# Reordering of the second attention layer's step on ACT, PE, DVE and Pool around the routing work and the overlapped expert tiles

A Trainium2 kernel in raw Bass, reviewed for correctness before it was run.

## The reference

~~~python
import numpy as np
import jax
import jax.numpy as jnp
def _softmax(x, axis=-1):
    return jax.nn.softmax(x, axis=axis)
def _gelu(x):
    return jax.nn.gelu(x, approximate=True)
def _silu(x):
    return jax.nn.silu(x)
def _sigmoid(x):
    return jax.nn.sigmoid(x)
def _layernorm(x, axis=-1, eps=1e-05):
    m = jnp.mean(x, axis=axis, keepdims=True)
    v = jnp.var(x, axis=axis, keepdims=True)
    return (x - m) / jnp.sqrt(v + eps)
def _scatter_add(tgt, idx, src, axis=0):
    return tgt.at[idx].add(src)
def _segment_sum(src, seg, n):
    return jax.ops.segment_sum(src, seg, n)
kernel_name = 'mk_hybrid_d1_jaxref_r8_485be2'
def setup_inputs(seed: int=0):
    np.random.seed(seed)
    _w = jnp.asarray
    def _L0_attn_a_setup():
        import jax, jax.numpy as jnp
        import numpy as np
        import math
        N_HEADS = 8
        def _head_dirs():
            t = np.array([[(i >> 2 & 1) * 2 - 1, (i >> 1 & 1) * 2 - 1, (i & 1) * 2 - 1] for i in range(8)], dtype=np.float32)
            return jnp.asarray(t / np.sqrt(3.0, dtype=np.float32))
        key = jax.random.key(seed)
        k1, k2, k3, k4 = jax.random.split(key, 4)
        B, T, C = (2, 256, 128)
        x = jax.random.normal(k1, (B, T, C), dtype=jnp.float32)
        w_qkv = jax.random.normal(k2, (C, 3 * C), dtype=jnp.float32) * (1.0 / math.sqrt(C))
        w_out = jax.random.normal(k3, (C, C), dtype=jnp.float32) * (1.0 / math.sqrt(C))
        head_scales = jax.random.normal(k4, (N_HEADS,), dtype=jnp.float32) * 0.1
        return {'x': x, 'w_qkv': w_qkv, 'w_out': w_out, 'head_scales': head_scales}
    _L0_attn_a_in = _L0_attn_a_setup()
    def _L0_attn_b_setup():
        import jax, jax.numpy as jnp
        import numpy as np
        NUM_HEADS = 16
        key = jax.random.key(seed)
        kx, kq, kk, kv = jax.random.split(key, 4)
        N, S, D = (2, 512, 128)
        scale = 1.0 / np.sqrt(D)
        x = jax.random.normal(kx, (N, S, D), dtype=jnp.float32)
        Wq = jax.random.normal(kq, (D, D), dtype=jnp.float32) * scale
        Wk = jax.random.normal(kk, (D, D), dtype=jnp.float32) * scale
        Wv = jax.random.normal(kv, (D, D), dtype=jnp.float32) * scale
        return {'x': x, 'Wq': Wq, 'Wk': Wk, 'Wv': Wv}
    _L0_attn_b_in = _L0_attn_b_setup()
    def _L0_ffn_setup():
        import jax, jax.numpy as jnp
        import numpy as np
        B, S, D, F, E = (2, 256, 128, 512, 8)
        LN_EPS = 1e-05
        def _layer_norm(x, gamma, beta):
            mu = jnp.mean(x, axis=-1, keepdims=True)
            var = jnp.mean(jnp.square(x - mu), axis=-1, keepdims=True)
            return (x - mu) * jax.lax.rsqrt(var + LN_EPS) * gamma + beta
        key = jax.random.key(seed)
        ks = jax.random.split(key, 8)
        def xavier(k, shape):
            fan_in, fan_out = (shape[-1], shape[-2])
            a = jnp.sqrt(6.0 / (fan_in + fan_out))
            return jax.random.uniform(k, shape, jnp.float32, -a, a)
        return {'tgt': jax.random.normal(ks[0], (B, S, D), jnp.float32), 'Wr': xavier(ks[1], (E, D)), 'br': jnp.zeros((E,), jnp.float32), 'W1': xavier(ks[2], (E, F, D)), 'b1': jnp.zeros((E, F), jnp.float32), 'W2': xavier(ks[3], (E, D, F)), 'b2': jnp.zeros((E, D), jnp.float32), 'gamma': jnp.ones((D,), jnp.float32), 'beta': jnp.zeros((D,), jnp.float32)}
    _L0_ffn_in = _L0_ffn_setup()
    _d = {'L0_attn_a_x': _L0_attn_a_in['x'], 'L0_attn_a_w_qkv': _L0_attn_a_in['w_qkv'], 'L0_attn_a_w_out': _L0_attn_a_in['w_out'], 'L0_attn_a_head_scales': _L0_attn_a_in['head_scales'], 'L0_attn_b_Wq': _L0_attn_b_in['Wq'], 'L0_attn_b_Wk': _L0_attn_b_in['Wk'], 'L0_attn_b_Wv': _L0_attn_b_in['Wv'], 'L0_ffn_Wr': _L0_ffn_in['Wr'], 'L0_ffn_br': _L0_ffn_in['br'], 'L0_ffn_W1': _L0_ffn_in['W1'], 'L0_ffn_b1': _L0_ffn_in['b1'], 'L0_ffn_W2': _L0_ffn_in['W2'], 'L0_ffn_b2': _L0_ffn_in['b2'], 'L0_ffn_gamma': _L0_ffn_in['gamma'], 'L0_ffn_beta': _L0_ffn_in['beta']}
    _x0 = _d['L0_attn_a_x']
    _d['L0_attn_a_x'] = jax.random.normal(jax.random.fold_in(jax.random.key(seed), 1), (16, 256, 128), dtype=_x0.dtype)
    del _x0
    return _d
def reference(L0_attn_a_x, L0_attn_a_w_qkv, L0_attn_a_w_out, L0_attn_a_head_scales, L0_attn_b_Wq, L0_attn_b_Wk, L0_attn_b_Wv, L0_ffn_Wr, L0_ffn_br, L0_ffn_W1, L0_ffn_b1, L0_ffn_W2, L0_ffn_b2, L0_ffn_gamma, L0_ffn_beta):
    def _L0_attn_a_ref(x, w_qkv, w_out, head_scales):
        import jax, jax.numpy as jnp
        import numpy as np
        import math
        N_HEADS = 8
        def _head_dirs():
            t = np.array([[(i >> 2 & 1) * 2 - 1, (i >> 1 & 1) * 2 - 1, (i & 1) * 2 - 1] for i in range(8)], dtype=np.float32)
            return jnp.asarray(t / np.sqrt(3.0, dtype=np.float32))
        B, T, C = x.shape
        H = N_HEADS
        hd = C // H
        scale = 1.0 / math.sqrt(hd)
        dirs = _head_dirs()
        qkv = (x @ w_qkv).reshape(B, T, 3, H, hd)
        q = jnp.transpose(qkv[:, :, 0], (0, 2, 1, 3))
        k = jnp.transpose(qkv[:, :, 1], (0, 2, 1, 3))
        v = jnp.transpose(qkv[:, :, 2], (0, 2, 1, 3))
        scores = jnp.einsum('bhqd,bhkd->bhqk', q, k) * scale
        causal = jnp.tril(jnp.ones((T, T), dtype=bool))
        scores = jnp.where(causal[None, None], scores, -jnp.inf)
        q_proj = jnp.einsum('bhtd,hd->bht', q[..., :3], dirs)
        k_proj = jnp.einsum('bhtd,hd->bht', k[..., :3], dirs)
        geo = q_proj[..., :, None] * k_proj[..., None, :]
        scores = scores + head_scales[None, :, None, None] * geo
        attn = jax.nn.softmax(scores, axis=-1)
        out = jnp.einsum('bhqk,bhkd->bqhd', attn, v).reshape(B, T, C)
        return out @ w_out
    def _L0_attn_b_ref(x, Wq, Wk, Wv):
        import jax, jax.numpy as jnp
        import numpy as np
        NUM_HEADS = 16
        N, S, D = x.shape
        H = NUM_HEADS
        hd = D // H
        q = (x @ Wq.T).reshape(N, S, H, hd).transpose(0, 2, 1, 3)
        k = (x @ Wk.T).reshape(N, S, H, hd).transpose(0, 2, 1, 3)
        v = (x @ Wv.T).reshape(N, S, H, hd).transpose(0, 2, 1, 3)
        energy = jnp.einsum('nhqd,nhkd->nhqk', q, k)
        attn = jax.nn.softmax(energy / jnp.sqrt(jnp.float32(hd)), axis=3)
        out = jnp.einsum('nhql,nhld->nhqd', attn, v)
        return out.transpose(0, 2, 1, 3).reshape(N, S, D)
    def _L0_ffn_ref(tgt, Wr, br, W1, b1, W2, b2, gamma, beta):
        import jax, jax.numpy as jnp
        import numpy as np
        B, S, D, F, E = (2, 256, 128, 512, 8)
        LN_EPS = 1e-05
        def _layer_norm(x, gamma, beta):
            mu = jnp.mean(x, axis=-1, keepdims=True)
            var = jnp.mean(jnp.square(x - mu), axis=-1, keepdims=True)
            return (x - mu) * jax.lax.rsqrt(var + LN_EPS) * gamma + beta
        logits = jnp.einsum('bsd,ed->bse', tgt, Wr) + br
        top_v, top_i = jax.lax.top_k(logits, 2)
        top_w = jax.nn.softmax(top_v, axis=-1)
        n_exp = logits.shape[-1]
        router_w = jnp.sum(jax.nn.one_hot(top_i, n_exp, dtype=top_w.dtype) * top_w[..., None], axis=-2)
        h = jnp.einsum('bsd,efd->bsef', tgt, W1) + b1
        h = jax.nn.relu(h)
        o = jnp.einsum('bsef,edf->bsed', h, W2) + b2
        tgt2 = jnp.einsum('bsed,bse->bsd', o, router_w)
        return _layer_norm(tgt + tgt2, gamma, beta)
    x = L0_attn_a_x
    x = x + _L0_attn_a_ref(_layernorm(x, axis=-1), L0_attn_a_w_qkv, L0_attn_a_w_out, L0_attn_a_head_scales)
    x = x + _L0_ffn_ref(_layernorm(x, axis=-1), L0_ffn_Wr, L0_ffn_br, L0_ffn_W1, L0_ffn_b1, L0_ffn_W2, L0_ffn_b2, L0_ffn_gamma, L0_ffn_beta)
    x = x + _L0_attn_b_ref(_layernorm(x, axis=-1), L0_attn_b_Wq, L0_attn_b_Wk, L0_attn_b_Wv)
    x = x + _L0_ffn_ref(_layernorm(x, axis=-1), L0_ffn_Wr, L0_ffn_br, L0_ffn_W1, L0_ffn_b1, L0_ffn_W2, L0_ffn_b2, L0_ffn_gamma, L0_ffn_beta)
    return x
_drawn_inputs = setup_inputs
def setup_inputs(seed=0):
    import zlib
    import numpy as np
    out = dict(_drawn_inputs(seed))
    spreads = {'L0_ffn_br': (0.0, 0.1),
     'L0_ffn_b1': (0.0, 0.1),
     'L0_ffn_b2': (0.0, 0.1),
     'L0_ffn_gamma': (1.0, 0.2),
     'L0_ffn_beta': (0.0, 0.1)}
    factors = {}
    for name, (base, spread) in spreads.items():
        noise = np.random.default_rng([zlib.crc32(name.encode()), seed]).standard_normal(out[name].shape)
        drawn = base * np.exp(spread * noise) if base else spread * noise
        out[name] = jnp.asarray(drawn.astype(out[name].dtype))
    for name, factor in factors.items():
        out[name] = (out[name] * factor).astype(out[name].dtype)
    return out
~~~

## The kernel before

This version passed the check below.

Parts that the change does not touch are left out, as marked.

~~~python
from contextlib import ExitStack
import numpy as np
import concourse.bass as bass
from concourse import mybir
F32 = mybir.dt.float32
BF16 = mybir.dt.bfloat16
I32 = mybir.dt.int32
U32 = mybir.dt.uint32
ACT = mybir.ActivationFunctionType
ALU = mybir.AluOpType
AX = mybir.AxisListType
P = 128
B = 16
T = 256
QC = T // P
NT = B * QC
F = 512
FC = F // P
E = 8
TILE = 256
NJ = (2 * B * T + E * (TILE - 1)) // TILE
SLOTS = 3
CNT = 2 * E + NJ + E + 3
WCOLS = F + FC * P + FC + P
EPS = 1e-5
MASKED = -1.0e30
PIPE = 8
RING = 3
REGION = B * T + TILE
SPARE = NJ - 2 * B * T // TILE
TABLE_AT = 20
TAIL = 22
EARLY = 14
LEVELS = B * T // TILE
FAR = 1000.0
assert EARLY <= (2 * T * (TABLE_AT - 8) - E * (TILE - 1) + TILE - 1) // TILE and LEVELS * E == P
ROW = P + 4
LC = 4
LAST_CHUNKS = NT // LC
PAIRS = 2 * B * T
COMBINE, NORM, PROJECT, STACK, MAXIMA, EXPS, LAST = range(7)
OUTPUT, ROUTE, SEND = (7, 6), (8, 7), (9, 8)
STAGES = 10
FIRST = 3
STAGES_OF = (PIPE + 1, PIPE + 1)
assert NJ % SLOTS == 0
BANK = [dict(mxT=0, oT=1, lnT=0, tT=0, qk=1, lg=0, v=0, onT=0, pr=0, rank=0),
        dict(mxT=0, lnT=0, v=0, qk=1, tT=0, lg=0, oT=0, oT2=1, rank=1)]
LAYERS = [
# ... lines 50 to 70 left out
class Waiting:
    def __init__(self, engine, semaphore):
        self.engine, self.semaphore = engine, semaphore
    def wait_ge(self, name, n, apart=False):
        if isinstance(n, At):
            assert n.c >= 1, (name, n.a, n.c)
            n = val(n)
            if apart:
                n = self.engine.to_reg(n)
                self.engine.wait_ge(self.semaphore("consts_made"), 1)
            self.engine.wait_ge(self.semaphore(name), n)
        elif n > 0:
            self.engine.wait_ge(self.semaphore(name), n)
# ... lines 84 to 94 left out
def build(nc, x_in, w_a, w_o, wq_t, w_b, hs_in, wr, br, wall, gamma, beta, consts, counts, id_in, pads, out):
    with ExitStack() as ctx:
        def sb(name, shape, dt=F32):
            return ctx.enter_context(nc.sbuf_tensor(name, shape, dt))
        def pb(name):
            return ctx.enter_context(nc.psum_tensor(name, [P, 512], F32))
        scr = [nc.dram_tensor(f"scr{i}", (2, 3, P, T), BF16).ap() for i in range(RING)]
        xs = nc.dram_tensor("xs", (E * REGION + SPARE * TILE, ROW), F32).ap()
        ys = nc.dram_tensor("ys", (PAIRS + (E + SPARE) * TILE, P), F32).ap()
# ... lines 104 to 195 left out
        def s_(name):
            if name not in sems:
                sems[name] = ctx.enter_context(nc.semaphore(name))
            return sems[name]
        for name in """consts_in x_in proj_in weights_in consts_made geo_made filled vaug_zero wq_ps wq_made ones_set spare_in
            c_add c_norm c_gam c_bet c_x
            n_stats1 n_stats n_eps n_rstd n_bias ln_ready lnT_ps lnT_sb qk_ps part1 less1 part2 less2 part3 v_ps v_sb
            max_ps max_read mxT_ps m_hi m_lo exp_ps exp_done av_done o_sb oT_ps rden_done on_done onT_ps onT_sb
            pr_ps x_ready t_stats1 t_stats t_eps t_rstd t_bias t_ready tT_ps tT_sb lg_ps lg_done mx8_done ix8_done
            diff e_done oh_done ohb_done den_done w0_done w1_done rank_ps place_done rank_read pick_done
            index_done id_done chain chosen_made table_ps tiles_known pad_known pads_in xT_ps xT_sb idw_done h_ps h_act h_dve y_ps
# ... lines 207 to 234 left out
        def attention_steps(eng, li, step, tiles_done):
            early = 1 - li
            def one(s, m, on_):
                s = s + early
                def more(*turns):
                    if isinstance(s, int) and TAIL <= s < TAIL + len(turns):
                        tiles_done(turns[s - TAIL])
                step(s, m + early, [k + early for k in on_], more)
# ... lines 243 to 251 left out
        CN, LN, TN = 0, 1, 2
# ... lines 253 to 279 left out
        def sp_results(sp, b, slot):
            sp.wait_ge("c_add", b + 1 - RING, apart=True)
            for k in range(2):
                src = ys[ds(b * T + k * B * T, T), :].rearrange("(c p) d -> p c d", p=P)
                nc.sync.dma_start(yg[:, slot, k, :, :], src).then_inc(s_(f"y_in{slot}"), 16)
        def pool_sum(pool, b, slot):
            pool.wait_ge(f"y_in{slot}", nth(b, slot, 0) * 32)
            pool.wait_ge("c_x", b + 1 - RING)
# ... lines 288 to 295 left out
        def early(li, s, on_):
            return li and COMBINE in on_ and MAXIMA not in on_
        def scale(eng, ops, b, slot):
            eng.wait_ge("c_norm", b + 1)
# ... lines 300 to 313 left out
        def both_norms(li, b, V, on_):
            which = ([CN] if COMBINE in on_ and li else []) + ([LN] if NORM in on_ else [])
            return which and slice(which[0], which[-1] + 1), V[0] if li else V[1]
        def misc(li, name, n, rows=P, at=0):
            return pX[BANK[li][name]][0:rows, at:at + n]
        def act_attention(act, li, tiles_done):
            L = LAYERS[li]
            H, hd, G, NB = L["H"], L["hd"], L["groups"], L["banks"]
            e0, g0, o0 = counts_of(li)
            OUT, RTE = OUTPUT[li], ROUTE[li]
            def step(s, m, on_, more):
                b, sl, V = names(li, s, m)
                def exp(st, g, k):
                    if st not in on_:
                        return
# ... lines 329 to 361 left out
                        act.wait_ge("lnT_ps", V[2])
                        act.wait_ge("v_ps", V[2] - RING)
                        nc.scalar.copy(lnT[:, sl[2], :], misc(li, "lnT", T)).then_inc(s_("lnT_sb"), 1)
                def experts_input():
                    if RTE in on_:
                        act.wait_ge("id_done", V[RTE] - 2)
                        act_normalise(act, lambda c: tile_of(x, b[RTE], c), lambda c: row[:, sl[RTE], c, 0, 0:P],
                                      TN, "t", V[RTE], sl[RTE]).then_inc(s_("t_ready"), 1)
                def input_columns():
                    if RTE in on_:
                        act.wait_ge("tT_ps", V[RTE])
                        nc.scalar.copy(tT[:, sl[RTE], :], misc(li, "tT", T)).then_inc(s_("tT_sb"), 1)
                def norm():
                    if NORM in on_:
                        act.wait_ge("lnT_ps", V[1] - RING)
                        act_normalise(act, lambda c: tile_of(x, b[1], c), lambda c: ln[:, sl[1], c, :], LN, "n",
                                      V[1], sl[0]).then_inc(s_("ln_ready"), 1)
                def choice():
                    if RTE in on_:
                        act.wait_ge("diff", V[RTE])
                        nc.scalar.activation(dv[:, sl[RTE], 1, :], dv[:, sl[RTE], 0, :], ACT.Exp)\
                            .then_inc(s_("e_done"), 1)
                if li == 0:
                    exp(LAST, 1, 0)
                    experts_input()
                    more(1, 1)
                    exp(LAST, 1, 1)
                    exp(LAST, 1, 2)
                    ln_columns()
                    results(LAST, 0)
                    exp(EXPS, 0, 0)
                    input_columns()
                    more(2, 0)
                    part(0)
                    exp(EXPS, 0, 1)
                    values()
                    if OUT in on_:
                        act.wait_ge("onT_ps", V[OUT])
                        nc.scalar.copy(onT[:, sl[OUT], :], misc(li, "onT", T)).then_inc(s_("onT_sb"), 1)
                    more(1, 2)
                    part(1)
                    exp(EXPS, 0, 2)
                    results(LAST, 1)
                    part(2)
                    norm()
                    choice()
                    more(1, 0)
                else:
                    more(1)
                    results(LAST, 0)
                    exp(LAST, 3, 0)
                    exp(LAST, 3, 1)
                    ln_columns()
                    exp(LAST, 3, 2)
                    exp(LAST, 3, 3)
                    exp(EXPS, 0, 0)
                    part(0)
                    exp(EXPS, 0, 1)
                    values()
                    experts_input()
                    more(1)
                    exp(EXPS, 0, 2)
                    part(1)
                    exp(EXPS, 0, 3)
                    input_columns()
                    more(2)
                    results(LAST, 1)
                    exp(EXPS, 1, 0)
                    exp(EXPS, 1, 1)
                    part(2)
                    exp(EXPS, 1, 2)
                    exp(EXPS, 1, 3)
                    exp(EXPS, 2, 0)
                    choice()
                    exp(EXPS, 2, 1)
                    exp(EXPS, 2, 2)
                    exp(EXPS, 2, 3)
                    norm()
            attention_steps(act, li, step, tiles_done)
        def stacked(b, slot, li):
            n = [16 * L["stacks"] for L in LAYERS]
            return nth(b, slot, 0) * n[li] + len(range(slot, B, RING)) * li * n[0]
        def key_rows(slot, L, j, of, n):
            src = scr[slot][1][j:j + of].rearrange("s (r h) t -> (s r) (h t)", h=L["H"])
            return src.unsqueeze(1).to_broadcast([of * L["hd"], n, L["H"] * T]) if n > 1 else src
        def query_rows(slot, L, n):
            return scr[slot][0][0:n].rearrange("s (r h) t -> r s (h t)", h=L["H"])
        def sp_attention(sp, li, tiles_done):
            L = LAYERS[li]
            H, hd, G, NB = L["H"], L["hd"], L["groups"], L["banks"]
            e0, g0, _ = counts_of(li)
            OUT, RTE = OUTPUT[li], ROUTE[li]
            def step(s, m, on_, more):
                b, sl, V = names(li, s, m)
                if COMBINE in on_:
                    sp_results(sp, b[0], sl[0])
                if EXPS in on_:
                    for i, made in enumerate(("m_hi", "m_lo")):
                        sp.wait_ge(made, V[EXPS], apart=True)
                        nc.sync.dma_start(qst[L["rows"] + i:L["rows"] + i + 1, sl[EXPS], 0:H, :],
                                     mparts[0:2 * H, sl[EXPS], i, :]).then_inc(s_(f"m_in{sl[EXPS]}"), 16)
                if STACK in on_:
                    i3 = sl[3]
                    sp.wait_ge(f"scr_w{i3}", 16 * nth(b[3], i3, li), apart=True)
                    sp.wait_ge("exp_ps", e0 + (b[3] - RING + 1) * G * NB, apart=True)
                    if isinstance(s, int) and s < STACK + RING:
                        sp.wait_ge("ones_set", 2 + li)
                    at = 0
                    for j, of, n in L["with_key"]:
                        rows = n * hd
                        dst = kst[at:at + of * rows, i3, 0:H, :].rearrange("p h t -> p (h t)")
                        nc.sync.dma_start(dst, key_rows(i3, L, j, of, n)).then_inc(s_(f"st_in{i3}"), 16)
                        for _ in range(of):
                            dst = qst[at:at + rows, i3, 0:H, :].rearrange("p h t -> p (h t)")
                            nc.sync.dma_start(dst, query_rows(i3, L, n)).then_inc(s_(f"st_in{i3}"), 16)
                            at += rows
                more(*((3, 5) if not li else (3,)))
                if RTE in on_:
                    sp.wait_ge("t_ready", V[RTE], apart=True)
                    nc.sync.dma_start(row[:, sl[RTE], :, 1, 0:P], row[:, sl[RTE], :, 0, 0:P])\
                        .then_inc(s_(f"t_cp{sl[RTE]}"), 16)
# ... lines 483 to 491 left out
        def pe_attention(pe, li, tiles_done):
            L = LAYERS[li]
            H, hd, G, NB, R = L["H"], L["hd"], L["groups"], L["banks"], L["rows"]
            e0, g0, o0 = counts_of(li)
            OUT, RTE = OUTPUT[li], ROUTE[li]
            def mask(dst, m):
                nc.tensor.matmul(dst, identb[:, :], m, start=True, stop=False, skip_group_check=True)
            def step(s, m, on_, more):
                if on_ == [SEND[li]]:
                    return
                b, sl, V = names(li, s, m)
                if li == 0 and isinstance(s, int) and s == MAXIMA:
                    pe.wait_ge("ones_set", 2)
                    pe.wait_ge("consts_made", 1)
# ... lines 506 to 508 left out
                def exp_bank(st, g, k):
# ... lines 510 to 512 left out
                    pe.wait_ge("exp_done", e0 + (b[st] * G + g) * NB + k - 1)
                    if k == 0 and g == 0:
                        pe.wait_ge(f"m_in{sl[st]}", nth(b[st], sl[st], li) * 32)
                    dst = pS[(g * NB + k) % 2]
# ... lines 517 to 530 left out
                def max_bank(g, k):
# ... lines 532 to 534 left out
                    pe.wait_ge("max_read", e0 + (b[4] * G + g) * NB + k - 1)
                    if k == 0 and g == 0:
                        pe.wait_ge(f"st_in{sl[4]}", stacked(b[4], sl[4], li))
                    dst = pM[(g * NB + k) % 2]
# ... lines 539 to 557 left out
                def weigh(st, g, kc):
# ... lines 559 to 568 left out
                    for j in range(4):
# ... lines 570 to 576 left out
                        mm = nc.tensor.matmul(pO[bank][32 * j:32 * j + 32, at:T], vaug[:, sl[st], kc, slot + j, :], rhs,
                                              start=(kc == 0 and half == 0), stop=(kc == QC - 1 and half == G // 2 - 1),
                                              skip_group_check=True)
                    if kc == QC - 1:
# ... lines 581 to 585 left out
                def ln_columns():
                    pe.wait_ge("m_lo", count(EXPS))
                    if PROJECT in on_:
                        pe.wait_ge("ln_ready", V[2])
                        transposes("lnT", lambda c: ln[:, sl[2], c, :]).then_inc(s_("lnT_ps"), 1)
                def input_columns():
                    if li:
                        pe.wait_ge("v_sb", count(4))
# ... lines 594 to 676 left out
                    mm.then_inc(s_("rank_ps"), 1)
                if li == 0:
                    more(1, 1)
                    banks(0, 0)
                    tokens_back(None)
                    maxima_rows()
                    banks(0, 1)
                    weigh(LAST, 0, 0)
                    ln_columns()
                    banks(0, 2)
                    weigh(LAST, 0, 1)
                    max_bank(1, 0)
                    input_columns()
                    more(1, 1)
                    exp_bank(EXPS, 0, 0)
                    queries_keys()
                    weigh(LAST, 1, 0)
                    logits()
                    more(1, 1)
                    banks(1, 1)
                    values()
                    less(1)
                    weigh(LAST, 1, 1)
                    pe.wait_ge("v_sb", count(4))
                    if OUT in on_:
                        pe.wait_ge("on_done", V[OUT])
                        transposes("onT", lambda c: on[:, sl[OUT], c, :]).then_inc(s_("onT_ps"), 1)
                    more(1, 0)
                    banks(1, 2)
                    if OUT in on_:
                        if isinstance(s, int):
                            pe.wait_ge("weights_in", 16 * 6)
                        pe.wait_ge("onT_sb", V[OUT])
                        for c in range(QC):
                            mm = nc.tensor.matmul(misc(li, "pr", P, at=c * P), onT[:, sl[OUT], c * P:(c + 1) * P],
                                                  wo[:, :], start=True, stop=True)
                        mm.then_inc(s_("pr_ps"), 1)
                    less(2)
                    more(1, 0)
                    ranks()
                else:
                    more(2)
                    banks(0, 0)
                    maxima_rows()
                    banks(0, 1)
                    weigh(LAST, 2, 0)
                    banks(0, 2)
                    ln_columns()
                    banks(0, 3)
                    weigh(LAST, 2, 1)
                    max_bank(1, 0)
                    queries_keys()
                    exp_bank(EXPS, 0, 0)
                    banks(1, 1)
                    values()
                    weigh(LAST, 3, 0)
                    banks(1, 2)
                    less(1)
                    banks(1, 3)
                    input_columns()
                    more(1)
                    weigh(LAST, 3, 1)
                    banks(2, 0)
                    weigh(EXPS, 0, 0)
                    logits()
                    more(1)
                    banks(2, 1)
                    less(2)
                    tokens_back(0)
                    banks(2, 2)
                    weigh(EXPS, 0, 1)
                    banks(2, 3)
                    banks(3, 0)
                    tokens_back(1)
                    banks(3, 1)
                    weigh(EXPS, 1, 0)
                    banks(3, 2)
                    banks(3, 3)
                    weigh(EXPS, 1, 1)
                    ranks()
                if isinstance(s, int) and s == TABLE_AT:
                    pe.wait_ge("max_read", counts_of(li + 1)[0])
                    table(pe, li, 0, pM[0])
            attention_steps(pe, li, step, tiles_done)
        def table(pe, li, part, bank):
            pe.wait_ge("chosen_made", 2 * li + part + 1)
            n = EARLY if part == 0 else NJ - EARLY
            for a in range(2):
                mm = nc.tensor.matmul(bank[0:1, a * NJ:a * NJ + n], value[:, a:a + 1], chosen[:, 0:n],
                                      start=(a == 0), stop=True, skip_group_check=True)
            mm.then_inc(s_("table_ps"), 1)
        def dve_weights(dve):
            nc.vector.tensor_copy(identb[:, :], cst[:, 0, :])
            nc.vector.tensor_scalar(minusb[:, :], cst[:, 0, :], -1.0, None, ALU.mult)
            dve.wait_ge("proj_in", 16 * 2)
            dve.wait_ge("wq_ps", 1)
            nc.vector.tensor_copy(wqkv[0][:, 0, :], pX[0][:, 0:P])
            nc.vector.tensor_scalar(wqkv[1][:, 0, :], wqkv[1][:, 0, :], float(LAYERS[1]["hd"]) ** -0.5, None,
                                    ALU.mult).then_inc(s_("wq_made"), 1)
        def dve_constants():
            nc.vector.tensor_copy(earlier[:, :], cst[:, 3, :])
            nc.vector.tensor_copy(run[:, :], first_row)
            for a in range(4):
                nc.vector.tensor_copy(maskm_n[:, a, :], cst[:, 1, :])
                ins = nc.vector.tensor_copy(maske_n[:, a, :], cst[:, 2, :])
            ins.then_inc(s_("consts_made"), 1)
        def dve_attention(dve, li, tiles_done):
            L = LAYERS[li]
            H, hd, G, NB = L["H"], L["hd"], L["groups"], L["banks"]
            e0, _, _ = counts_of(li)
            OUT, RTE = OUTPUT[li], ROUTE[li]
            TNS = (OUT, RTE)[li]
            def step(s, m, on_, more):
                b, sl, V = names(li, s, m)
                def maxima(g, k):
                    if MAXIMA not in on_:
                        return
                    c, heads = score_banks(L, g)[k]
                    dve.wait_ge("max_ps", e0 + (b[4] * G + g) * NB + k + 1)
                    qc = {"wide": 1, "narrow": 0}.get(c, c)
                    a, n = 2 * heads[0] + qc, len(heads)
                    nc.vector.tensor_reduce(mx[:, sl[4], a:a + 2 * n - 1:2],
                                            pM[(g * NB + k) % 2][:, :].rearrange("p (h w) -> p h w", h=n),
                                            axis=AX.X, op=ALU.max).then_inc(s_("max_read"), 1)
                def norms(i):
# ... lines 802 to 804 left out
                    slot = sl[0]
                    if i == -1 and NORM in on_:
                        if li:
                            dve.wait_ge("c_x", V[1] - B, apart=True)
# ... lines 809 to 811 left out
                        ins = dve_stats(lambda c: tile_of(x, b[1], c), LN, slot)
                        if not (COMBINE in on_ and li):
                            ins.then_inc(s_("n_stats1"), 1)
                    elif i == -1:
                        return
                    elif i == 0:
                        if COMBINE in on_ and li:
                            dve.wait_ge("c_add", b[0] + 1, apart=True)
                            dve_stats(lambda c: r[:, sl[0], c, :], CN, slot).then_inc(s_("n_stats1"), 1)
# ... lines 821 to 841 left out
                def choose(i):
# ... lines 843 to 845 left out
                    if i == 0:
                        if li == 0 and isinstance(s, int):
                            dve.wait_ge("weights_in", 16 * 6)
                        dve.wait_ge("lg_ps", v)
# ... lines 850 to 870 left out
                    else:
                        dve.wait_ge("oh_done", v)
                        nc.vector.tensor_tensor(ohb[:, slot, :, :], oh[:, :, 0, :], oh[:, :, 1, :], ALU.add)\
                            .then_inc(s_("ohb_done"), 1)
                def send_to(i):
                    st = SEND[li] if li else RTE
                    if st not in on_:
# ... lines 878 to 920 left out
                def x_ready():
                    if OUT not in on_:
                        return
                    if li:
                        dve.wait_ge("on_done", B + (b[OUT] + 1) * 2)
                        more = on[:, sl[OUT], :, :]
                    else:
                        dve.wait_ge("pr_ps", V[OUT])
                        more = misc(li, "pr", T).rearrange("p (c d) -> p c d", c=QC)
                    nc.vector.tensor_tensor(x[:, tok(b[OUT]), :], x[:, tok(b[OUT]), :], more, ALU.add)\
                        .then_inc(s_("x_ready"), 1)
                def t_stats(i):
                    if TNS in on_ and i < 2:
                        v, slot = V[TNS], sl[TNS]
                        if i == 0:
                            dve.wait_ge("x_ready", v, apart=True)
                            dve_stats(lambda c: tile_of(x, b[TNS], c), TN, slot).then_inc(s_("t_stats1"), 1)
                        elif i == 1:
                            dve.wait_ge("t_stats1", v, apart=True)
                            dve_mean_var(TN, slot).then_inc(s_("t_stats"), 1)
                    if RTE in on_ and i == 2:
                        dve_bias(dve, TN, "t", V[RTE], sl[RTE])
                if isinstance(s, int) and s == TABLE_AT:
                    dve_choose(dve, li, 0)
                if isinstance(s, int) and s == TABLE_AT + 1:
                    dve_table(dve, li, 0, pM[0])
                if li == 0:
                    maxima(0, 0)
                    shift(0)
                    t_stats(2)
                    more(1, 1)
                    shift(1)
                    norms(-1)
                    maxima(0, 1)
                    norms(1)
                    normed(0)
                    more(1, 1)
                    maxima(0, 2)
                    maxima(1, 0)
                    choose(0)
                    norms(2)
                    maxima(1, 1)
                    choose(1)
                    choose(2)
                    more(1, 0)
                    maxima(1, 2)
                    choose(3)
                    choose(4)
                    more(1, 0)
                    x_ready()
                    t_stats(0)
                    t_stats(1)
                    more(1, 1)
                    for i in range(4):
                        send_to(i)
                else:
                    maxima(0, 0)
                    shift(0)
                    shift(1)
                    maxima(0, 1)
                    t_stats(0)
                    maxima(0, 2)
                    t_stats(1)
                    maxima(0, 3)
                    send_to(0)
                    maxima(1, 0)
                    send_to(1)
                    more(1)
                    maxima(1, 1)
                    send_to(2)
                    t_stats(2)
                    maxima(1, 2)
                    send_to(3)
                    more(2)
                    norms(-1)
                    maxima(1, 3)
                    maxima(2, 0)
                    norms(0)
                    choose(0)
                    maxima(2, 1)
                    choose(1)
                    norms(1)
                    maxima(2, 2)
                    choose(2)
                    normed(0)
                    maxima(2, 3)
                    maxima(3, 0)
                    choose(3)
                    maxima(3, 1)
                    choose(4)
                    norms(2)
                    if early(li, s, on_):
                        normalise(dve, nc.vector, b[0], sl[0])
                        scale(dve, nc.vector, b[0], sl[0])
                        shift_and_add(dve, nc.vector, b[0], sl[0])
                    maxima(3, 2)
                    normed(1)
                    maxima(3, 3)
                    more(1)
                    x_ready()
            def with_setup(s, m, on_, more):
                step(s, m, on_, more)
                if li == 0 and s == 1:
                    dve_weights(dve)
                if li == 0 and s == 2:
                    dve_constants()
            attention_steps(dve, li, with_setup, tiles_done)
        def pool_attention(pool, li, tiles_done):
            OUT, RTE, SND = OUTPUT[li], ROUTE[li], SEND[li]
            L = LAYERS[li]
            G, NB = L["groups"], L["banks"]
            e0 = counts_of(li)[0]
            def step(s, m, on_, more):
                b, sl, V = names(li, s, m)
                def paced(st, g, k):
                    if st in on_:
                        pool.wait_ge("exp_done", e0 + (b[st] * G + g) * NB + k + 1, apart=True)
                def number():
                    if SND not in on_:
                        return
                    slot = sl[SND]
                    if li == 0 and isinstance(s, int):
                        pool.wait_ge("weights_in", 16 * 6)
                    pool.wait_ge("index_done", V[SND])
                    if not isinstance(s, int) or b[SND]:
                        pool.wait_ge(f"scat{(slot - 1) % RING}", sent(b[SND] - 1, (slot - 1) % RING, li))
                    pool.wait_ge(f"t_cp{slot}", nth(b[SND], slot, li) * 16)
                    if li == 0 and isinstance(s, int):
                        pool.wait_ge("flags_set", 2)
                    nc.gpsimd.tensor_copy(row[:, slot, :, :, P].bitcast(I32), ids[:, tok(b[SND]), :])\
                        .then_inc(s_("id_done"), 1)
                    pool.wait_ge("id_done", V[SND], apart=True)
                def send(c, k, st, g, bank):
                    if SND not in on_:
                        return
                    slot = sl[SND]
                    paced(st, g, bank)
                    nc.gpsimd.indirect_dma_start(
                        out=xs, out_offset=bass.IndirectOffsetOnAxis(ap=index[:, slot, c, k:k + 1], axis=0),
                        in_=row[:, slot, c, k, :], in_offset=None).then_inc(s_(f"scat{slot}"), 16)
                which, v = both_norms(li, b, V, on_)
                slot = sl[0]
                if COMBINE in on_ and li:
                    pool_sum(pool, b[0], slot)
                if li:
                    if RTE in on_:
                        pool_rstd(pool, TN, "t", V[RTE], sl[RTE])
                    more(0, 2)
                    number()
                    send(0, 0, EXPS, 0, 2)
                    send(0, 1, EXPS, 1, 0)
                    more(1, 1)
                    send(1, 0, EXPS, 1, 2)
                    if which:
                        pool_rstd(pool, which, "n", v, slot)
                    if COMBINE in on_ and li and not early(li, s, on_):
                        normalise(pool, nc.gpsimd, b[0], slot)
                        scale(pool, nc.gpsimd, b[0], slot)
                        shift_and_add(pool, nc.gpsimd, b[0], slot)
                    send(1, 1, EXPS, 2, 2)
                else:
                    more(0, 1, 2)
                    number()
                    send(0, 0, LAST, 1, 0)
                    if which:
                        pool_rstd(pool, which, "n", v, slot)
                    send(0, 1, LAST, 1, 2)
                    more(1, 1, 1)
                    send(1, 0, EXPS, 0, 1)
                    send(1, 1, EXPS, 0, 2)
                    more(2, 0, 0)
                    if OUT in on_:
                        pool_rstd(pool, TN, "t", V[OUT], sl[OUT])
            attention_steps(pool, li, step, tiles_done)
        chained = [0]
        def link(dve, ins):
            chained[0] += 1
            ins.then_inc(s_("chain"), 1)
            dve.wait_ge("chain", chained[0])
        def dve_choose(dve, li, part):
            n0 = B if part else TABLE_AT - 8
            dve.wait_ge("rank_read", B * li + n0)
            if part:
                nc.vector.tensor_copy(pad_row[:, :], run[:, :]).then_inc(s_("pad_known"), 1)
            else:
                for k in range(SLOTS):
                    dve.wait_ge(f"w_in{k}", 16 * (NJ // SLOTS) * li)
            dve.wait_ge("table_ps", 2 * li + part)
            link(dve, nc.vector.scalar_tensor_tensor(out=ct_i[:, :], in0=run[:, :],
                                                     scalar=float(TILE - 1) if part else 0.0, in1=first_row,
                                                     op0=ALU.add, op1=ALU.subtract))
            link(dve, nc.vector.tensor_scalar(ct_s[:, :], ct_i[:, :], TILE.bit_length() - 1, None,
                                              ALU.logical_shift_right))
            link(dve, nc.vector.tensor_copy(tiles[:, :], ct_s[:, :]))
            nc.vector.tensor_scalar(terms[:, 0:E], tiles[:, :], level, None, ALU.min)
            link(dve, nc.vector.scalar_tensor_tensor(out=terms[:, E:2 * E], in0=tiles[:, :], scalar=level, in1=below,
                                                     op0=ALU.is_gt, op1=ALU.mult))
            link(dve, nc.vector.tensor_reduce(place_of[:, :], terms[:, 0:2 * E + part], axis=AX.X, op=ALU.add))
            n = NJ - EARLY if part else EARLY
            nc.vector.tensor_scalar(chosen[:, 0:n], iotaj[:, 0:n], FAR, place_of[:, 0:1], ALU.subtract, ALU.is_equal)\
                .then_inc(s_("chosen_made"), 1)
            if part:
                link(dve, nc.vector.tensor_reduce(total[:, :], tiles[:, :], axis=AX.X, op=ALU.add))
                link(dve, nc.vector.tensor_scalar(past[:, 0:n], iotaj[:, EARLY:NJ], total[:, 0:1], float(E * LEVELS + E),
                                                  ALU.subtract, ALU.add))
                nc.vector.scalar_tensor_tensor(out=spare[:, 0:n], in0=past[:, 0:n], scalar=float(E * LEVELS + E),
                                               in1=past[:, 0:n], op0=ALU.is_ge, op1=ALU.mult)
# ... lines 1128 to 1184 left out
        def pe_experts(pe, li):
# ... lines 1186 to 1194 left out
            def body(j, k):
# ... lines 1196 to 1207 left out
                for f in range(FC):
                    pe.wait_ge("h_dve" if f % 2 else "h_act", (n0 + j) * 2 + f // 2 + 1)
                    for c in range(QC):
                        mm = nc.tensor.matmul(pY[:, c * P:(c + 1) * P], hT[:, f, c * P:(c + 1) * P],
                                              wsl[:, k, F + f * P:F + (f + 1) * P],
                                              start=(f == 0 and c == 0), stop=(f == FC - 1), skip_group_check=True)
                mm.then_inc(s_("y_ps"), 1)
            return Tiles(body)
# ... lines 1216 to 1270 left out
        def pool_experts(pool, li):
            def body(j, k):
# ... lines 1273 to 1277 left out
                at = j - (NJ - NT)
                if li and at >= 0:
                    if at == 0:
                        pool.wait_ge("t_ready", 2 * B)
                    nc.gpsimd.tensor_tensor(x[:, at, :], x[:, at, :], bet[:, 0, :], ALU.add).then_inc(s_("x_bet"), 1)
                at = j - EARLY - 4
                if not li and 0 <= at < 2 * RING:
                    pool_fill_slot(pool, at)
            return Tiles(body)
# ... lines 1287 to 1466 left out
def kernel(**inputs):
# ... lines 1468 to 1472 left out
    D = P
    def by_row(w, H, order=slice(None)):
        return w.reshape(D, H, D // H)[:, order].transpose(0, 2, 1).reshape(D, D)
    HA, HB = LAYERS[0]["H"], LAYERS[1]["H"]
# ... lines 1477 to 1510 left out
    arrays = {
# ... lines 1512 to 1517 left out
        "hs_in": _np.tile(a["L0_attn_a_head_scales"], D // HA).reshape(D, 1),
# ... lines 1519 to 1527 left out
    for name, array in arrays.items():
        array = _np.ascontiguousarray(array)
        given["in_" + name] = array
        aps[name] = nc.dram_tensor("in_" + name, array.shape, _mybir.dt.from_np(array.dtype),
                                   kind="ExternalInput").ap()
    out = nc.dram_tensor("out_x", (B, T, D), F32, kind="ExternalOutput").ap()
# ... lines 1534 to 1537 left out
~~~

## The change

The change retunes the order in which four engines issue one pipeline step of layer 1, so that the exponential stream is interrupted less. ACT runs another exponential bank before normalising the experts' input. PE transposes that input after the last weighting of the finished block, giving ACT more time. DVE starts the router statistics and the send indices sooner, and Pool computes the router's rstd before summing the expert results.

~~~diff
--- before.py
+++ after.py
@@ -417,11 +417,11 @@
                     exp(EXPS, 0, 0)
                     part(0)
                     exp(EXPS, 0, 1)
                     values()
+                    exp(EXPS, 0, 2)
                     experts_input()
                     more(1)
-                    exp(EXPS, 0, 2)
                     part(1)
                     exp(EXPS, 0, 3)
                     input_columns()
                     more(2)
@@ -732,11 +732,11 @@
                     weigh(LAST, 3, 0)
                     banks(1, 2)
                     less(1)
                     banks(1, 3)
-                    input_columns()
                     more(1)
                     weigh(LAST, 3, 1)
+                    input_columns()
                     banks(2, 0)
                     weigh(EXPS, 0, 0)
                     logits()
                     more(1)
@@ -976,23 +976,23 @@
                 else:
                     maxima(0, 0)
                     shift(0)
                     shift(1)
+                    t_stats(0)
                     maxima(0, 1)
-                    t_stats(0)
+                    send_to(0)
                     maxima(0, 2)
+                    send_to(1)
                     t_stats(1)
                     maxima(0, 3)
-                    send_to(0)
+                    send_to(2)
                     maxima(1, 0)
-                    send_to(1)
+                    send_to(3)
                     more(1)
                     maxima(1, 1)
-                    send_to(2)
                     t_stats(2)
+                    more(2)
                     maxima(1, 2)
-                    send_to(3)
-                    more(2)
                     norms(-1)
                     maxima(1, 3)
                     maxima(2, 0)
                     norms(0)
@@ -1001,10 +1001,10 @@
                     choose(1)
                     norms(1)
                     maxima(2, 2)
                     choose(2)
+                    maxima(2, 3)
                     normed(0)
-                    maxima(2, 3)
                     maxima(3, 0)
                     choose(3)
                     maxima(3, 1)
                     choose(4)
@@ -1059,13 +1059,13 @@
                         out=xs, out_offset=bass.IndirectOffsetOnAxis(ap=index[:, slot, c, k:k + 1], axis=0),
                         in_=row[:, slot, c, k, :], in_offset=None).then_inc(s_(f"scat{slot}"), 16)
                 which, v = both_norms(li, b, V, on_)
                 slot = sl[0]
-                if COMBINE in on_ and li:
-                    pool_sum(pool, b[0], slot)
                 if li:
                     if RTE in on_:
                         pool_rstd(pool, TN, "t", V[RTE], sl[RTE])
+                    if COMBINE in on_:
+                        pool_sum(pool, b[0], slot)
                     more(0, 2)
                     number()
                     send(0, 0, EXPS, 0, 2)
                     send(0, 1, EXPS, 1, 0)
~~~

## The check

The check is the build for the chip, then a run in the instruction-level simulator with its race detector on. The run must end, and the outputs must be finite and agree with the reference within bounds. The ways it can end:

A. it passes
B. a data race: two accesses to the same memory (SBUF, PSUM or DRAM) that nothing orders, a PSUM bank conflict among them
C. a semaphore race: a wait that different increments can meet, or an increment or clear that is not ordered with a wait and can change what the wait sees
D. deadlock or hang: instructions wait on each other for ever, whether the build finds the cycle, the simulator stops, or the run times out
E. NaN or inf turns up in an output or on the way
F. wrong values: finite, but they differ from the reference by more than the check allows
G. a read of memory that was never written or still holds another tile's data, or an access out of bounds
H. the build refuses the kernel: no space, an operand or instruction that the hardware rules do not allow, or a check of the builder such as low-precision accumulation
I. the chip stops the program with an error

## The review, before the run

No instruction body changes; only issue order inside each engine changes. Operands, shapes, dtypes and numerics are therefore as before. The risks are wait cycles and orderings that were implied by the old sequence.

**Steady steps (all stages on)**
- ACT: `exp(EXPS, 0, 2)` now precedes `experts_input()`. It needs PE's `banks(1, 2)`, which follows `values()` and `weigh(LAST, 3, 0)`. Neither needs `t_ready`. `part(1)` still follows PE's `less(1)`. Safe.
- PE: `input_columns()` after `weigh(LAST, 3, 1)` still waits for `v_sb`, so the pX[0] reuse stays guarded. The weighting writes `pO`. ACT's `results(LAST, 1)` follows its `input_columns()`, but nothing PE does before the transposes needs that result. Safe.
- DVE: `t_stats(0)` waits for `x_ready`, which DVE issued at the end of the previous step. `send_to` uses ranks that PE finished a step earlier. `send_to` still precedes this step's `choose`, and its last part waits for `pick_done`, so the earlier choice is not overwritten too soon. Safe.
- DVE: `maxima(2, 3)` before `normed(0)` frees a pM bank earlier and puts `normed(0)` behind its `max_ps` wait, but PE reaches `banks(2, 3)` without this step's `on_done`. Safe.
- Pool: `pool_rstd` for "t" needs DVE's `t_stats(1)`, which does not depend on this step's `pool_sum`. DVE wants `c_add` only at `norms(0)`. Safe.

**The tail step**

`more(...)` acts when `TAIL <= s < TAIL + len(turns)`. A one-entry call therefore fires only at s = 22. For layer 1, `early` is 0 and block = s − stage. At s = 22 only ROUTE (stage 7, block 15) and SEND (stage 8, block 14) are on. The exp, max and weigh calls are no-ops, but `input_columns()` is live on both ACT and PE.

Order at s = 22, with tiles numbered by the turns taken:
- ACT: tile 0, `experts_input`, tile 1, `input_columns`, tiles 2 and 3, `choice`. The sequence is unchanged.
- PE before: tiles 0 and 1, `input_columns`, tile 2, `logits`, tile 3.
- PE after: tiles 0 and 1, tile 2, `input_columns`, `logits`, tile 3.
- DVE: tile 0, `t_stats(2)`, tiles 1 and 2, `choose`, tile 3. This is consistent with both PE orders.

PE's expert body waits with `pe.wait_ge("h_dve" if f % 2 else "h_act", (n0 + j) * 2 + f // 2 + 1)`. With j = 2 and f = 0 it needs the first `h_act` of tile 2. With NJ = 39 and n0 = 39 for layer 1, that is a count of 83. Two increments per tile means ACT's tiles 0 and 1 bring the count only to 82. ACT's tile 2 lies behind `act.wait_ge("tT_ps", V[RTE])`, where V[RTE] = 32 for block 15 of layer 1. PE supplies that `tT_ps` increment only in `input_columns()`, which now sits behind its tile 2.

The cycle is: PE tile 2 → `h_act` → ACT tile 2 → ACT `input_columns` → `tT_ps` → PE `input_columns` → PE tile 2. No other engine can break it, because the transpose into PSUM is PE's own. DVE then stops at `lg_ps`.

The cycle could be escaped only if ACT's body j produced the hidden units of tile j + 1, and those bodies are not shown. The evidence is against it. Each of ACT, PE and DVE takes four turns at s = 22 in layer 1. Layer 0 keeps the matching split: PE has `input_columns` between tiles 0 and 1, and so does ACT. The old layer-1 order matched in the same way.

The place that deserves the least trust is PE's `more(1)` ahead of `input_columns()`. Steps before s = 22 run as in the steady analysis, so an earlier race report looks unlikely.

Chances: A 9%, B 3%, C 2%, D 83%, E 0.5%, F 1%, G 1%, H 0.5%, I 0%.

Forecast: D

## The result

The version deadlocked.

~~~text
DeadlockException: Deadlock detected!
simulate(): machine quiescent with 48 timeline(s) still parked — deadlock:
  core 0 I-13013: parked on DeviceAcquire { device: Engine { engine: PE, component: WAIT_STAGE }, role: OTHER, parts: DeviceParts { mask: 65535, mode: 0 } }
  core 0 I-13013: parked on SemWait { wait: SyncWait { sync_type: semaphore, id: 184, ant_name: Some("h_act"), wait_mode: sem_ge_imm, wait_value: Some(83), wait_reg: None }, receive_overhead_ns: 29 }
  core 0 I-13014: parked on DeviceAcquire { device: Engine { engine: PE, component: WAIT_STAGE }, role: OTHER, parts: DeviceParts { mask: 65535, mode: 0 } }
  core 0 I-13016: parked on DeviceAcquire { device: Engine { engine: PE, component: WAIT_STAGE }, role: OTHER, parts: DeviceParts { mask: 65535, mode: 0 } }
  core 0 I-13017: parked on DeviceAcquire { device: Engine { engine: PE, component: WAIT_STAGE }, role: OTHER, parts: DeviceParts { mask: 65535, mode: 0 } }
  core 0 I-13019: parked on DeviceAcquire { device: Engine { engine: PE, component: WAIT_STAGE }, role: OTHER, parts: DeviceParts { mask: 65535, mode: 0 } }
  core 0 I-13020: parked on DeviceAcquire { device: Engine { engine: PE, component: WAIT_STAGE }, role: OTHER, parts: DeviceParts { mask: 65535, mode: 0 } }
  core 0 I-13022: parked on DeviceAcquire { device: Engine { engine: PE, component: WAIT_STAGE }, role: OTHER, parts: DeviceParts { mask: 65535, mode: 0 } }
  core 0 I-13023: parked on DeviceAcquire { device: Engine { engine: PE, component: WAIT_STAGE }, role: OTHER, parts: DeviceParts { mask: 65535, mode: 0 } }
  core 0 I-16182: parked on SemWait { wait: SyncWait { sync_type: semaphore, id: 155, ant_name: Some("tT_ps"), wait_mode: sem_ge_imm, wait_value: Some(32), wait_reg: None }, receive_overhead_ns: 8 }
  core 0 I-16184: parked on DeviceAcquire { device: Engine { engine: Activation, component: WAIT_STAGE }, role: OTHER, parts: DeviceParts { mask: 65535, mode: 0 } }
  core 0 I-18020: parked on SemWait { wait: SyncWait { sync_type: semaphore, id: 189, ant_name: Some("yt_sb"), wait_mode: sem_ge_imm, wait_value: Some(42), wait_reg: None }, receive_overhead_ns: 8 }
  core 0 I-2226: parked on SemWait { wait: SyncWait { sync_type: semaphore, id: 182, ant_name: Some("idw_done"), wait_mode: sem_ge_imm, wait_value: Some(42), wait_reg: None }, receive_overhead_ns: 0 }
  core 0 I-6826: parked on SemWait { wait: SyncWait { sync_type: semaphore, id: 157, ant_name: Some("lg_ps"), wait_mode: sem_ge_imm, wait_value: Some(32), wait_reg: None }, receive_overhead_ns: 7 }
[cut]
~~~

## The repair

A later version passed the same check. Against the failing version:

~~~diff
--- before.py
+++ after.py
@@ -727,21 +727,21 @@
                     max_bank(1, 0)
                     queries_keys()
                     exp_bank(EXPS, 0, 0)
                     banks(1, 1)
                     values()
                     weigh(LAST, 3, 0)
                     banks(1, 2)
                     less(1)
                     banks(1, 3)
-                    more(1)
                     weigh(LAST, 3, 1)
                     input_columns()
+                    more(1)
                     banks(2, 0)
                     weigh(EXPS, 0, 0)
                     logits()
                     more(1)
                     banks(2, 1)
                     less(2)
                     tokens_back(0)
                     banks(2, 2)
                     weigh(EXPS, 0, 1)
~~~

## Why

**The place.** In layer 1's PE step the change moved `input_columns()` below a `more(1)` and below `weigh(LAST, 3, 1)`. Crossing the `weigh` is harmless. Crossing the `more(1)` is the fault.

**When `more` acts.** It runs tiles only when `TAIL <= s < TAIL + len(turns)`. A call with one entry therefore acts only at s = 22, and at every other step moving it changes nothing. In layer 1 the block is s − stage, so at s = 22 ROUTE (stage 7) holds block 15, the last one. `input_columns()` is live there on ACT and PE, while the LAST and EXPS calls have no block left.

**Code order at s = 22, counting tiles by turns:**
- ACT: `more(1)` is tile 0, then `experts_input()`, `more(1)` is tile 1, `input_columns()`, `more(2)` is tiles 2 and 3.
- PE before the change: `more(2)` is tiles 0 and 1, `input_columns()`, `more(1)` is tile 2, `logits()`, `more(1)` is tile 3.
- PE after the change: tiles 0 and 1, tile 2, `input_columns()`, `logits()`, tile 3.

**The cycle.**
1. PE's second expert product waits for `(n0 + j) * 2 + f // 2 + 1`. Even values of f use `h_act`, so ACT owes two increments per tile.
2. NJ is (8192 + 2040) // 256 = 39. With n0 = 39, tile 2 at f = 0 needs 83, while ACT's tiles 0 and 1 bring the count to 82. PE's I-13013 is parked on `h_act` at 83.
3. ACT's tile 2 lies behind `act.wait_ge("tT_ps", V[RTE])`, which is 32 for block 15 of layer 1. I-16182 is parked on `tT_ps` at 32, and I-16184 is held up at the Activation engine's wait stage.
4. The 32nd `tT_ps` comes from PE's `input_columns()`, which now lies behind PE's tile 2. PE waits for ACT, and ACT waits for PE.

The rest follows from this. DVE's `dve.wait_ge("lg_ps", v)` is parked at 32, because `logits()` also lies behind PE's tile 2. `yt_sb` and `idw_done` are parked at 42. That would be 39 + 3, tile 2, if each rises once per tile, but the code for those waits is left out.

**The repair.** It moves that one `more(1)` below `input_columns()`. At s = 22 PE again runs tiles 0 and 1, `input_columns()`, tile 2, `logits()`, tile 3, the order of the version that passed. ACT gets its 32nd `tT_ps`, drains the transpose and reaches its own tile 2. This removes the cycle; it does not hide it from the check.

**Lines that play no part.** The repair keeps `weigh(LAST, 3, 1)` ahead of `input_columns()`. It also keeps every edit on ACT, DVE and Pool, and it passed, so none of those is at fault.

**Not settled.** The expert bodies of ACT and DVE are left out, as are parts of those of PE and Pool, so ACT's two increments per tile are read from PE's wait formula. The parked 83 fits that reading: it places PE in tile 2 with `h_act` short of 83, but the count that `h_act` had reached is not printed. The list of parked instructions is cut. Nothing shown measures whether the new order is faster.

## On a chip

It would hang on a chip too. By the Trainium skill's "Trainium Architecture — The Big Picture", each engine runs its own instruction stream and synchronises only through semaphores, and its "TensorE: Matmul & The Clock Gate" says matmuls stay in program order, so PE could not bring the later transposes forward. "Debugging Trainium Hangs" lists unsatisfiable semaphore waits as a cause of hangs; no chip run is shown.

## The review in hindsight

The review was right in letter and cause. The deciding step was to evaluate the one-entry `more(...)` calls at the one step where they act, s = 22, and list the tiles of ACT and PE side by side. In the steady steps `more(1)` does nothing, and the reorder looks sound there.

It then put numbers on both ends before the run: `h_act` at 83 against 82 available, and `tT_ps` at 32 for block 15. The tool printed both awaited values, 83 and 32. It also foresaw that DVE would stop at `lg_ps`.

It named one escape, that ACT's body might work a tile ahead, and set it aside on the evidence of matching turn counts and the matching layer 0 order. The bodies were not there to check, so leaving some chance for a pass was fair. Its findings that the ACT, DVE and Pool edits were safe are borne out by the repair, which keeps them all and passes.

## What to carry to other kernels

When a call is moved across a hook that is empty on most trips, work out the trip on which the hook acts and write down each engine's order for that trip alone. If two engines hand results both ways, as PE and ACT do here through `tT_ps` and `h_act`, check that neither engine waits for a result that the other issues only after a wait on something the first issues later. Moving one on a single engine can close a cycle even though every wait still has its increment somewhere in the code. Comparing the awaited value with the increments issued ahead of the stalled point can show it before a run.
